# A change to a kernel

A Trainium2 kernel in raw Bass. Each change is traced through the code before it is run; then its result is given, and at the end why.

## The inputs

From the reference program:

~~~python
kernel_name = 'mk_adj_resnorm_d2_adj_r2_e01957'
_drawn_inputs = setup_inputs
def setup_inputs(seed: int=0):
    np.random.seed(seed)
    _w = jnp.asarray
    def _rec_inputs():
        import jax
        import jax.numpy as jnp
        _gk = jax.random.key(seed)
        x = -0.0002928 + 1 * jax.random.normal(jax.random.fold_in(_gk, 1), (2048, 512), jnp.float32)
        _a = jax.random.bernoulli(jax.random.fold_in(_gk, 2), 0.000976562, (2048, 2048))
        _a = jnp.logical_or(_a, jnp.swapaxes(_a, -1, -2))
        _a = jnp.logical_or(_a, jnp.eye(2048, dtype=bool))
        _af = _a.astype(jnp.float32)
        adj = _af
        return (x, adj)
    x, adj = _rec_inputs()
    def _L0_gnn_setup():
        import jax, jax.numpy as jnp
        import numpy as np
        N = 2048
        D_IN = 512
        H = 16
        DH = D_IN // H
        ALPHA = 0.2
        MASK_VAL = -65500.0
        key = jax.random.key(seed)
        ks = jax.random.split(key, 7)
        x = jax.random.normal(ks[0], (N, D_IN), dtype=jnp.float32)
        adj = jax.random.randint(ks[1], (N, N), 0, 2).astype(jnp.float32)
        s = 1.0 / np.sqrt(D_IN)
        W_seq = jax.random.normal(ks[2], (D_IN, D_IN), dtype=jnp.float32) * s
        a1 = jax.random.normal(ks[3], (DH,), dtype=jnp.float32) / np.sqrt(DH)
        a2 = jax.random.normal(ks[4], (DH,), dtype=jnp.float32) / np.sqrt(DH)
        W_out = jax.random.normal(ks[5], (D_IN, D_IN), dtype=jnp.float32) * s
        b_out = jax.random.normal(ks[6], (D_IN,), dtype=jnp.float32) * 0.01
        return {'x': x, 'adj': adj, 'W_seq': W_seq, 'a1': a1, 'a2': a2, 'W_out': W_out, 'b_out': b_out}
    _L0_gnn_all = _L0_gnn_setup()
    _L0_gnn_in = {k: v for k, v in _L0_gnn_all.items() if k in ('W_seq', 'a1', 'a2', 'W_out', 'b_out')}
    del _L0_gnn_all
    def _L1_gnn_setup():
        import jax, jax.numpy as jnp
        import numpy as np
        N = 4096
        IN_FEATURES = 512
        OUT_FEATURES = 512
        key = jax.random.key(seed)
        k_x, k_adj, k_w, k_b = jax.random.split(key, 4)
        x = jax.random.normal(k_x, (N, IN_FEATURES), dtype=jnp.float32)
        adj = jax.random.uniform(k_adj, (N, N), dtype=jnp.float32)
        stdv = 1.0 / np.sqrt(OUT_FEATURES)
        weight = jax.random.uniform(k_w, (IN_FEATURES, OUT_FEATURES), dtype=jnp.float32, minval=-stdv, maxval=stdv)
        bias = jax.random.uniform(k_b, (OUT_FEATURES,), dtype=jnp.float32, minval=-stdv, maxval=stdv)
        return {'x': x, 'adj': adj, 'weight': weight, 'bias': bias}
    _L1_gnn_all = _L1_gnn_setup()
    _L1_gnn_in = {k: v for k, v in _L1_gnn_all.items() if k in ('weight', 'bias')}
    del _L1_gnn_all
    return {'x': x, 'adj': adj, 'L0_gnn_W_seq': _L0_gnn_in['W_seq'], 'L0_gnn_a1': _L0_gnn_in['a1'], 'L0_gnn_a2': _L0_gnn_in['a2'], 'L0_gnn_W_out': _L0_gnn_in['W_out'], 'L0_gnn_b_out': _L0_gnn_in['b_out'], 'L1_gnn_weight': _L1_gnn_in['weight'], 'L1_gnn_bias': _L1_gnn_in['bias']}
def setup_inputs(seed=0):
    import zlib
    import numpy as np
    out = dict(_drawn_inputs(seed))
    spreads = {}
    factors = {'L0_gnn_b_out': 3.896, 'L1_gnn_bias': 3.878}
    for name, (base, spread) in spreads.items():
        noise = np.random.default_rng([zlib.crc32(name.encode()), seed]).standard_normal(out[name].shape)
        drawn = base * np.exp(spread * noise) if base else spread * noise
        out[name] = jnp.asarray(drawn.astype(out[name].dtype))
    for name, factor in factors.items():
        out[name] = (out[name] * factor).astype(out[name].dtype)
    return out
~~~

## The kernel

This version passes the check below. Parts that the changes do not touch are left out, as marked.

~~~python
import concourse.bass as bass
from concourse import mybir
from contextlib import ExitStack
P = 128
N = 2048
D = 512
H = 16
DH = D // H
T = N // P
KC = D // P
HALVES = 2
TH = T // HALVES
NH = N // HALVES
C = DH + 1
CV = 2 * C
CW = 2 * CV
# ... lines 17 to 19 left out
BANK = 512
TB = BANK // CW
# ... lines 22 to 24 left out
UP = 64.0
FP8_ONE = 56
EPS = 1e-5
fp32, fp16, bf16 = mybir.dt.float32, mybir.dt.float16, mybir.dt.bfloat16
fp8, u8, u32 = mybir.dt.float8e4, mybir.dt.uint8, mybir.dt.uint32
ALU = mybir.AluOpType
ACT = mybir.ActivationFunctionType
# ... lines 32 to 38 stand in the diff
            return ctx.enter_context(nc.sbuf_tensor(name, shape, dt))
        def pb(name, shape, dt):
            return ctx.enter_context(nc.psum_tensor(name, shape, dt))
# ... lines 42 to 204 stand in the diff
                for s in range(2):
# ... lines 206 to 240 stand in the diff
            dve.wait_ge(e_step, 1)
            nc.vector.scalar_tensor_tensor(lr[:], tt[:], SLOPE, tt[:], ALU.mult, ALU.max).then_inc(e_step, 1)
# ... lines 243 to 282 stand in the diff
                    for b in range(TH):
# ... lines 284 to 315 stand in the diff
        def sb(name, shape, dt):
            return ctx.enter_context(nc.sbuf_tensor(name, shape, dt))
        def pb(name, shape, dt):
            return ctx.enter_context(nc.psum_tensor(name, shape, dt))
        def sem(name):
            return ctx.enter_context(nc.semaphore(name))
        edge = [sb(f"edge{a}", [P, T, NH], u8) for a in range(2)]
        vcur = [sb(f"vcur{a}", [P, T, CW], fp16) for a in range(2)]
        s1b = [sb(f"s1b{a}", [P, NH], fp32) for a in range(2)]
        s2c = [sb(f"s2c{a}", [P, 2, T], fp32) for a in range(2)]
        tile = sb("tile", [P, T, P], u8)
        esum = [sb(f"esum{a}", [P, TH, CW], fp32) for a in range(2)]
        asum = sb("asum", [P, H, CV], fp32)
        pair = sb("pair", [P, TH, 2, C], fp32)
# ... lines 330 to 337 left out
        pool_passed = sem("pool_passed")
# ... lines 339 to 342 left out
        plain_done = sem("plain_done")
        head_out = sem("head_out")
        plain_out = sem("plain_out")
        joined = sem("joined")
# ... lines 347 to 353 stand in the diff
        @block.sync
        def _(sp):
            def load(it, half, p, first):
                for a in range(2):
                    g = 2 * it + a
                    if not first:
                        sp.wait_ge(masked, NCH * (g - 1))
                    sp.dma_start(s1b[a][:], s1_rows[bass.ds(2 * p + a, 1), bass.ds(half * NH, NH)]
                                 .to_broadcast([P, NH])).then_inc(head_in[a], 16)
                    sp.dma_start(s2c[a][:], S2[:, 2 * p + a, :, :]).then_inc(head_in[a], 16)
                    if not first:
                        sp.wait_ge(head_done, g - 1)
                    sp.dma_start(vcur[a][:], V[:, 2 * p + a, :, :]).then_inc(v_in[a], 16)
                    if a == 0:
                        if not first:
                            sp.wait_ge(plain_done, 3 * it)
                        sp.dma_start(tile[:], adjT[:, it, :, :]).then_inc(tile_in, 16)
            load(0, 0, 0, True)
            with sp.Fori(1, PAIRS) as p:
                load(p, 0, p, False)
            with sp.Fori(0, PAIRS) as p:
                load(p + PAIRS, 1, p, False)
        @block.scalar
        def _(act):
# ... lines 378 to 384 stand in the diff
                                     pe_e[a][:, 2, 0:(TH - 2 * TB) * CW], ACT.Copy).then_inc(head_out, 1)
            def slots(it, first):
                for a in range(2):
                    g = 2 * it + a
# ... lines 389 to 391 left out
                    for c in range(NCH):
                        for j in range(CH * c + CH // 2, CH * (c + 1)):
                            ins = nc.scalar.activation(edge[a][:, j, :].bitcast(fp8), s1b[a][:], ACT.Sigmoid,
                                                       bias=s2c[a][:, 1, j:j + 1], scale=STEEP, saturate=False)
                        ins.then_inc(act_sign, 1)
# ... lines 397 to 403 left out
        def _(dve):
# ... lines 405 to 409 left out
            def slots(it, half, first):
                for a in range(2):
# ... lines 412 to 415 left out
                    def sign(c):
                        for j in range(CH * c, CH * c + CH // 2):
                            ins = nc.vector.tensor_scalar(edge[a][:, j, :], s1b[a][:], s2c[a][:, 0, j:j + 1],
# ... lines 419 to 445 left out
        def _(pe):
            def plain_sum(it, k, first):
# ... lines 448 to 452 left out
                for j in range(T):
                    ins = nc.tensor.matmul(pe_a[k % 2][:, 0:(h1 - h0) * CV], tile[:, j, :].bitcast(fp8),
# ... lines 455 to 457 left out
            def slots(it, first):
                for a in range(2):
# ... lines 460 to 463 left out
                    for c in range(NCH):
                        pe.wait_ge(masked, NCH * g + c + 1).then_inc(pe_passed, 1)
                        for j in range(CH * c, CH * (c + 1)):
                            for i in range(TH):
                                b, o = i // TB, (i % TB) * CW
                                ins = nc.tensor.matmul(pe_e[a][:, b, o:o + CW],
# ... lines 470 to 472 left out
                    ins.then_inc(head_done, 1)
                    for k in ((0,), (1, 2))[a]:
                        plain_sum(it, k, first)
            slots(0, True)
            with pe.Fori(1, ITER) as it:
# ... lines 478 to 490 stand in the diff
                for s in range(2):
                    pool.wait_ge(p_step, 3 * g + s + 1).then_inc(pool_passed, 1)
                    nc.gpsimd.tensor_tensor(hid[:, half * TH:(half + 1) * TH, h, :],
                                            hid[:, half * TH:(half + 1) * TH, h, :], pair[:, :, s, :],
                                            ALU.add).then_inc(p_step, 1)
                pool.wait_ge(p_step, 3 * g + 3)
            def join_plain(t):
                pool.wait_ge(plain_out, 3 * t + 3)
                nc.gpsimd.tensor_tensor(plain[:], asum[:, :, 0:C], asum[:, :, C:CV], ALU.add).then_inc(joined_a, 1)
                pool.wait_ge(joined_a, t + 1).then_inc(pool_passed, 1)
                nc.gpsimd.tensor_tensor(plain[:], plain[:], spread(AB[:, t, 1, :][:, :, None], [P, H, C]),
                                        ALU.mult).then_inc(q_step, 1)
                pool.wait_ge(q_step, 2 * t + 1).then_inc(pool_passed, 1)
                nc.gpsimd.tensor_tensor(hid[:, t], hid[:, t], plain[:], ALU.subtract).then_inc(q_step, 1)
# ... lines 505 to 519 left out
def finish(nc, x, w_out, b_out, w1, b1, out, adjT, hid):
    ctx = ExitStack()
    with ctx:
        def sb(name, shape, dt):
            return ctx.enter_context(nc.sbuf_tensor(name, shape, dt))
        def pb(name, shape, dt):
            return ctx.enter_context(nc.psum_tensor(name, shape, dt))
        def sem(name):
            return ctx.enter_context(nc.semaphore(name))
        wf = [sb(f"wf{m}", [P, KC, D], fp32) for m in range(2)]
        wh = [sb(f"wh_{m}", [P, KC, D], fp16) for m in range(2)]
        wl = [sb(f"wl_{m}", [P, KC, D], fp16) for m in range(2)]
        bias = sb("bias", [P, 2, D], fp32)
        idf = sb("idf2", [P, P], fp32)
# ... lines 534 to 542 left out
        st = sb("st", [P, 2, 6], fp32)
# ... lines 544 to 547 left out
        x1 = sb("x1", [P, T, D], fp32)
# ... lines 549 to 556 left out
        ones_set = sem("ones_set2")
        ident_ready = sem("ident2")
        w_high = sem("w_high2")
        w_split = sem("w_split2")
# ... lines 561 to 577 left out
        x1_ready = sem("x1_ready")
# ... lines 579 to 584 left out
        pool_passed = sem("pool_passed2")
# ... lines 586 to 588 left out
        def over_tiles(eng, slot, ahead=None):
# ... lines 590 to 621 left out
        def _(pool):
            nc.gpsimd.memset(idf[:], 1.0).then_inc(ones_set, 1)
            nc.gpsimd.memset(consts[:, 0:1], EPS).then_inc(ones_set, 1)
            nc.gpsimd.memset(consts[:, 1:2], -0.5).then_inc(ones_set, 1)
            pool.wait_ge(ones_set, 3)
            nc.gpsimd.affine_select(out=idf[:], in_=idf[:], compare_op=ALU.is_equal, fill=0.0, base=0,
                                    pattern=[[-1, P]], channel_multiplier=1).then_inc(ident_ready, 1)
            pool.wait_ge(rec_ready, 1)
            def normalise(t, u):
                nc.gpsimd.tensor_tensor(ht[:, u, :].rearrange("p (h d) -> p h d", h=H), hid[:, t, :, 0:DH],
                                        spread(rec[:, t, :][:, :, None], [P, H, DH]), ALU.mult).then_inc(hid_ready, 1)
            def rstd(n, t, u):
                pool.wait_ge(var_ready, n + t + 1)
                nc.gpsimd.tensor_tensor(ve[:, u], mv[:, u, 1:2], consts[:, 0:1], ALU.add).then_inc(eps_added, 1)
                pool.wait_ge(eps_added, n + t + 1)
                nc.gpsimd.tensor_tensor(rs[:, u], ve[:, u], consts[:, 1:2], ALU.pow).then_inc(rstd_ready, 1)
            def residual(t, u, i, first):
                pool.wait_ge(x_in[u], 16 * i + 16)
                if not first:
                    pool.wait_ge(x1_ready, t - 1)
                pool.wait_ge(y_elu, t + 1)
                nc.gpsimd.tensor_tensor(z[:, u], ye[:, u], xr[:, u], ALU.add).then_inc(z_ready, 1)
                rstd(0, t, u)
            def slot(t, u, i, first):
                pool.wait_ge(turned, t + 1)
                normalise(t + 2, u)
                residual(t, u, i, first)
            for u in range(2):
                normalise(u, u)
            for u in range(2):
                slot(u, u, 0, True)
            with pool.Fori(1, T // 2 - 1) as i:
                for u in range(2):
                    slot(2 * i + u, u, i, False)
            for u in range(2):
                residual(T - 2 + u, u, T // 2 - 1, False)
            def again(t, u, i, first):
                pool.wait_ge(x1_ready, t + 1)
                pool.wait_ge(turned, T + t - 1).then_inc(pool_passed, 1)
                nc.gpsimd.tensor_copy(ht[:, u, :], x1[:, t, :]).then_inc(hid_ready, 1)
            over_tiles(pool, again)
            def second_residual(t, u, i, first):
# ... lines 664 to 666 left out
                nc.gpsimd.tensor_tensor(z[:, u], ye[:, u], x1[:, t, :], ALU.add).then_inc(z_ready, 1)
                rstd(T, t, u)
            over_tiles(pool, second_residual)
        @block.scalar
        def _(act):
            for m in range(2):
                act.wait_ge(w_in, 32)
                nc.scalar.activation(wh[m][:], wf[m][:], ACT.Copy, scale=UP).then_inc(w_high, 1)
            def high(n, t, u, first):
                act.wait_ge(turned, n + t + 1)
                if not first:
                    act.wait_ge(mixed, n + t - 1)
                nc.scalar.activation(th[:, u], pt[u][:], ACT.Copy).then_inc(t_high, 1)
            def elu(t, u, i, first):
                act.wait_ge(y_ready, t + 1)
                nc.scalar.activation(yr[:, u], y[:, u], ACT.Relu, scale=-1.0).then_inc(y_neg, 1)
                act.wait_ge(y_neg, t + 1)
                if not first:
                    act.wait_ge(z_ready, t - 1)
                nc.scalar.activation(ye[:, u], yr[:, u], ACT.Exp, scale=-1.0).then_inc(y_exp, 1)
# ... lines 687 to 716 left out
        def _(dve):
            nc.vector.reciprocal(rec[:], hid[:, :, :, DH]).then_inc(rec_ready, 1)
            for m in range(2):
                dve.wait_ge(w_high, m + 1)
                nc.vector.scalar_tensor_tensor(wl[m][:], wf[m][:], UP, wh[m][:], ALU.mult,
                                               ALU.subtract).then_inc(w_split, 1)
            dve.wait_ge(b_in, 32)
            def low(n, t, u):
                dve.wait_ge(t_high, n + t + 1)
                nc.vector.tensor_tensor(tl[:, u], pt[u][:], th[:, u], ALU.subtract).then_inc(t_split, 1)
            def norm(n, t, u, dst, ready):
                dve.wait_ge(z_ready, n + t + 1)
                nc.vector.bn_stats(st[:, u], z[:, u]).then_inc(stats_ready, 1)
                dve.wait_ge(stats_ready, n + t + 1).then_inc(dve_passed, 1)
                nc.vector.bn_aggr(mv[:, u], st[:, u]).then_inc(var_ready, 1)
                dve.wait_ge(rstd_ready, n + t + 1)
                nc.vector.tensor_scalar(dst, z[:, u], mv[:, u, 0:1], rs[:, u], ALU.subtract,
                                        ALU.mult).then_inc(ready, 1)
            def biased(t, u, first):
                dve.wait_ge(mixed, t + 1)
                if not first:
                    dve.wait_ge(y_elu, t - 1)
                nc.vector.scalar_tensor_tensor(y[:, u], pm[u][:], 1.0 / UP, bias[:, 0, :], ALU.mult,
                                               ALU.add).then_inc(y_ready, 1)
            def elu(t, u):
                dve.wait_ge(y_exp, t + 1)
                nc.vector.tensor_scalar(y[:, u], y[:, u], 0.0, -1.0, ALU.max, ALU.add).then_inc(y_pos, 1)
                dve.wait_ge(y_pos, t + 1)
                nc.vector.tensor_tensor(ye[:, u], y[:, u], ye[:, u], ALU.add).then_inc(y_elu, 1)
# ... lines 746 to 769 stand in the diff
            low(T, 0, 0)
            with dve.Fori(0, T // 2 - 1) as i:
                for u in range(2):
                    low(T, 2 * i + u + 1, 1 - u)
                    s_low(2 * i + u, u)
            low(T, T - 1, 1)
            s_low(T - 2, 0)
            s_low(T - 1, 1)
            def second(t, u, first):
                dve.wait_ge(gathered, t + 1)
                if not first:
                    dve.wait_ge(z_ready, T + t - 1)
                nc.vector.scalar_tensor_tensor(ye[:, u], po[u][:], 1.0 / UP, bias[:, 1, :], ALU.mult,
                                               ALU.add).then_inc(o_step, 1)
            def normed(t, u, i, first):
                if not first:
                    dve.wait_ge(stored[u], 16 * i)
                norm(T, t, u, y[:, u], o_ready)
            second(0, 0, True)
            second(1, 1, True)
            normed(0, 0, 0, True)
            second(2, 0, False)
            normed(1, 1, 0, True)
            with dve.Fori(1, T // 2 - 1) as i:
                for u in range(2):
                    second(2 * i + u + 1, 1 - u, False)
                    normed(2 * i + u, u, i, False)
            second(T - 1, 1, False)
# ... lines 798 to 800 left out
        def _(pe):
            pe.wait_ge(ident_ready, 1)
            def turn(n, t, u, first):
# ... lines 804 to 806 left out
                for k in range(KC):
                    last = nc.tensor.transpose(pt[u][:, k, :], ht[:, u, k * P:(k + 1) * P], idf[:])
                last.then_inc(turned, 1)
            def mix(n, t, u, m, free, first):
# ... lines 811 to 813 left out
                for k in range(KC):
                    for q, (lhs, rhs) in enumerate(((th, wh[m]), (th, wl[m]), (tl, wh[m]))):
                        last = nc.tensor.matmul(pm[u][:], lhs[:, u, k, :], rhs[:, k, :],
# ... lines 817 to 845 left out
            def gather(t, u, i, first):
# ... lines 847 to 849 left out
                for j in range(T):
                    for q, s in enumerate((sh, sl)):
                        last = nc.tensor.matmul(po[u][:], tile[u][:, j, :].bitcast(fp8), s[:, j, :],
                                                start=(j == 0 and q == 0), stop=(j == T - 1 and q == 1))
                last.then_inc(gathered, 1)
# ... lines 855 to 861 stand in the diff
    with ExitStack() as ctx:
        adjT = ctx.enter_context(nc.sbuf_tensor("adjT", [P, T, T, P], u8))
        hid = ctx.enter_context(nc.sbuf_tensor("hid", [P, T, H, C], fp32))
        with ExitStack() as mid:
# ... lines 866 to 872 stand in the diff
        'L1_gnn_weight', 'L1_gnn_bias']
_OUTS = [((2048, 512), 'float32')]
def kernel(**inputs):
# ... lines 876 to 881 left out
    for name in _INS:
        a = _np.ascontiguousarray(inputs[name])
        arrays[f"in_{name}_dram"] = a
        args.append(nc.dram_tensor(f"in_{name}_dram", a.shape, _mybir.dt.from_np(a.dtype), kind="ExternalInput").ap())
    for i, (shape, dtype) in enumerate(_OUTS):
# ... lines 887 to 891 left out
~~~

## The check

Each version is built for the chip and then run in the instruction-level simulator with its race detector on. The run must end, and the outputs must be finite and agree with the reference within bounds. A version can fail by a data race, a semaphore race, a deadlock, NaN or inf, wrong values, a read of memory that it has not written, or a refusal by the build. The simulator fills memory that was never written with NaN and refuses most reads of bytes that still belong to an earlier tile. The race detector takes semaphore waits and drains, with what follows from them, as order. Queue order serves between TensorE's matmuls and transposes, except in the row-tile case below; on another engine it does not order a compute instruction's write after an earlier compute instruction's read, whatever the distance. It also counts as data races, when nothing orders them, two engines on one PSUM bank and 32-partition quadrant, reads included; two matmuls from different row tiles of one tiling mode into one bank and quadrant; and two Pool instructions in which different Q7 cores both read or both write the same 16 partitions, the cores being counted from each operand's start partition. A wait on an engine's compute instruction covers its earlier compute instructions. Most reads of SBUF or PSUM bytes last written under another tensor's name are refused, padding included.

## Change 1, to the kernel above

~~~diff
--- before.py
+++ after.py
@@ -32,7 +32,7 @@
 AX = mybir.AxisListType
 def spread(ap, shape):
     return ap.to_broadcast(shape)
-def project_nodes(nc, x, adj, w, a1, a2, s1_rows, g_rows, adjT, hid, V, AB, S2):
+def project_nodes(nc, x, adj, w, a1, a2, s1_rows, adjT, hid, V, AB, S2):
     ctx = ExitStack()
     with ctx:
         def sb(name, shape, dt):
@@ -42,163 +42,152 @@
         def sem(name):
             return ctx.enter_context(nc.semaphore(name))
         WX = D + 2 * H
-        xt = sb("xt", [P, 2, D], fp32)
         at = sb("at", [P, 2, N], fp32)
+        XB = N // D
+        xt = at[:].rearrange("p u (q d) -> p (u q) d", q=XB)
         ab = sb("ab", [P, 2, N], bf16)
-        xh = sb("xh", [P, 2, KC, P], fp16)
-        xl = sb("xl", [P, 2, KC, P], fp16)
+        parts = hid[:].rearrange("p t h c -> p (t h c)").bitcast(fp16)[:, 0:2 * T * D].rearrange(
+            "p (w t k n) -> p w t k n", w=2, t=T, k=KC)
+        xh, xl = parts[:, 0], parts[:, 1]
         wf = sb("wf", [P, KC, WX], fp32)
         wp = sb("wp", [P, H, DH], fp32)
         wh = sb("wh", [P, KC, WX], fp16)
         wl = sb("wl", [P, KC, WX], fp16)
         av = sb("av", [P, 2, DH], fp32)
-        seq = hid[:].rearrange("p t h c -> p (t h c)")[:, 0:T * D].rearrange("p (t d) -> p t d", t=T)
         sc = sb("sc", [P, T, 2, H], fp32)
-        srow = at[0:2 * H, 0, :]
+        srow = ab[0:2 * H, :, :].rearrange("p u n -> p (u n)").bitcast(fp32)
         gmx = sb("gmx", [2 * H, 1], fp32)
-        G = sb("G", [P, H], fp32)
+        grow = sb("grow", [1, 2 * H], fp32)
+        ones = sb("ones", [1, P], fp32)
+        G = sb("G", [P, 2 * H], fp32)
         tt = sb("tt", [P, T, H], fp32)
         lr = sb("lr", [P, T, H], fp32)
         ea = sb("ea", [P, 2, T, H], fp32)
         F = sb("F", [P, 2, T, H], fp32)
-        vt = wf[:].rearrange("p k n -> p (k n)")[:, 0:2 * T * CV].rearrange("p (u t a c) -> p u t a c", u=2, t=T, a=2)
+        vt = wf[:].rearrange("p k n -> p (k n)")[:, 0:2 * H * CV].rearrange("p (u h a c) -> p u h a c", u=2, h=H, a=2)
         idf = sb("idf", [P, P], fp32)
         idb = sb("idb", [P, P], bf16)
         pxt = [pb(f"pxt{u}", [P, KC, P], fp32) for u in range(2)]
         psq = [pb(f"psq{u}", [P, D], fp32) for u in range(2)]
         psc = [pb(f"psc{u}", [P, 2 * H], fp32) for u in range(2)]
         pat = [pb(f"pat{u}", [P, TH, P], bf16) for u in range(2)]
+        rows = [psq[0][0:2 * H, :], psq[1][0:2 * H, :],
+                pxt[0][0:2 * H].rearrange("h a b -> h (a b)"), pxt[1][0:2 * H].rearrange("h a b -> h (a b)")]
         w_loaded = sem("w_loaded")
         a_loaded = sem("a_loaded")
         x_loaded = [sem(f"x_loaded{u}") for u in range(2)]
         adj_loaded = [sem(f"adj_loaded{u}") for u in range(2)]
         ones_set = sem("ones_set")
         ident_ready = sem("ident_ready")
+        w_prod = sem("w_prod")
         w_step = sem("w_step")
         w_high = sem("w_high")
         w_split = sem("w_split")
-        adj_cast = sem("adj_cast")
         x_turned = sem("x_turned")
         x_high = sem("x_high")
         x_split = sem("x_split")
-        adj_turned = sem("adj_turned")
-        adj_out = sem("adj_out")
-        projected = sem("projected")
-        seq_out = sem("seq_out")
+        scored = sem("scored")
         score_out = sem("score_out")
         score_turned = sem("score_turned")
         row_out = sem("row_out")
         row_max = sem("row_max")
+        max_turned = sem("max_turned")
+        max_row = sem("max_row")
+        max_spread = sem("max_spread")
+        g_ready = sem("g_ready")
         row_stored = sem("row_stored")
-        g_stored = sem("g_stored")
-        g_loaded = sem("g_loaded")
         e_step = sem("e_step")
         exp_in = sem("exp_in")
         exp_out = sem("exp_out")
-        pos_scaled = sem("pos_scaled")
-        neg_scaled = sem("neg_scaled")
+        cast_low = sem("cast_low")
+        cast_high = sem("cast_high")
+        adj_turned = sem("adj_turned")
+        adj_out = sem("adj_out")
+        projected = sem("projected")
+        scaled = sem("scaled")
         v_high = sem("v_high")
         v_split = sem("v_split")
-        passed = sem("passed_a")
+        pool_passed = sem("pool_passed_a")
+        BODY = 2 * XB
         block = ctx.enter_context(nc.Block())
         @block.sync
         def _(sp):
             sp.dma_start(wf[:, :, 0:D], w.rearrange("(k p) n -> p k n", p=P)).then_inc(w_loaded, 16)
             sp.dma_start(av[:, 0, :], a1[None, :].to_broadcast([P, DH])).then_inc(a_loaded, 16)
             sp.dma_start(av[:, 1, :], a2[None, :].to_broadcast([P, DH])).then_inc(a_loaded, 16)
+            for b in range(T // XB):
+                u = b % 2
+                if b >= 2:
+                    sp.wait_ge(x_turned, XB * (b - 1))
+                sp.dma_start(xt[:, u * XB:(u + 1) * XB, :],
+                             x[b * XB:(b + 1) * XB, :, :].rearrange("q p d -> p q d")).then_inc(x_loaded[u], 16)
             def load(t, u, first):
-                if not first:
-                    sp.wait_ge(x_turned, t - 1)
-                sp.dma_start(xt[:, u, :], x[t, :, :]).then_inc(x_loaded[u], 16)
-                if not first:
-                    sp.wait_ge(adj_cast, t - 1)
+                if first:
+                    sp.wait_ge(x_turned, T - XB * (1 - u))
+                else:
+                    sp.wait_ge(cast_low, t - 1)
+                    sp.wait_ge(cast_high, t - 1)
                 sp.dma_start(at[:, u, :], adj[t, :, :]).then_inc(adj_loaded[u], 16)
             for u in range(2):
                 load(u, u, True)
             with sp.Fori(1, T // 2) as i:
                 for u in range(2):
                     load(2 * i + u, u, False)
-            sp.wait_ge(row_out, 4)
-            sp.dma_start(s1_rows[:, :], srow[0:H, :]).then_inc(row_stored, 16)
-            sp.wait_ge(row_max, 1)
-            sp.dma_start(g_rows[:, :], gmx[H:2 * H, :]).then_inc(g_stored, 16)
-            sp.wait_ge(g_stored, 16)
-            sp.dma_start(G[:, :], g_rows.rearrange("h o -> o h").to_broadcast([P, H])).then_inc(g_loaded, 16)
             sp.wait_ge(row_stored, 16)
         @block.gpsimd
         def _(pool):
             nc.gpsimd.memset(idf[:], 1.0).then_inc(ones_set, 1)
             nc.gpsimd.memset(idb[:], 1.0).then_inc(ones_set, 1)
-            pool.wait_ge(ones_set, 2)
+            nc.gpsimd.memset(ones[:], 1.0).then_inc(ones_set, 1)
+            pool.wait_ge(ones_set, 3)
             for m in (idf, idb):
                 nc.gpsimd.affine_select(out=m[:], in_=m[:], compare_op=ALU.is_equal, fill=0.0, base=0,
                                         pattern=[[-1, P]], channel_multiplier=1).then_inc(ident_ready, 1)
+            pool.wait_ge(row_out, 4)
+            pool.wait_ge(row_max, 1)
+            pool.wait_ge(row_stored, 16)
             def cast(t, u, i, first):
                 pool.wait_ge(adj_loaded[u], 16 * i + 16)
                 if not first:
-                    pool.wait_ge(adj_turned, 2 * t - 2).then_inc(passed, 1)
-                nc.gpsimd.tensor_copy(ab[:, u, :], at[:, u, :]).then_inc(adj_cast, 1)
+                    pool.wait_ge(adj_turned, 2 * t - 2).then_inc(pool_passed, 1)
+                nc.gpsimd.tensor_copy(ab[:, u, NH:N], at[:, u, NH:N]).then_inc(cast_high, 1)
             for u in range(2):
                 cast(u, u, 0, True)
             with pool.Fori(1, T // 2) as i:
                 for u in range(2):
                     cast(2 * i + u, u, i, False)
-            pool.wait_ge(exp_out, 2)
-            pool.wait_ge(seq_out, T)
-            def scale(h, u, first):
-                if not first:
-                    pool.wait_ge(v_split, h - 1)
-                nc.gpsimd.tensor_tensor(vt[:, u, :, 0, 0:DH], seq[:, :, bass.ds(h * DH, DH)],
-                                        spread(F[:, 0, :, bass.ds(h, 1)], [P, T, DH]), ALU.mult).then_inc(pos_scaled, 1)
-            for u in range(2):
-                scale(u, u, True)
-            with pool.Fori(1, H // 2) as i:
-                for u in range(2):
-                    scale(2 * i + u, u, False)
         @block.scalar
         def _(act):
             act.wait_ge(w_step, 2 * KC)
             nc.scalar.activation(wh[:], wf[:], ACT.Copy, scale=UP).then_inc(w_high, 1)
-            def evict_seq(t, u):
-                act.wait_ge(projected, t + 1)
-                nc.scalar.activation(seq[:, t, :], psq[u][:], ACT.Copy).then_inc(seq_out, 1)
-            def slot(t, u, first, second):
-                act.wait_ge(x_turned, t + 1)
-                if not first and not second:
-                    act.wait_ge(projected, t - 1)
-                nc.scalar.activation(xh[:, u], pxt[u][:], ACT.Copy).then_inc(x_high, 1)
-                for f in range(2):
-                    act.wait_ge(adj_turned, 2 * t + f + 1)
-                    nc.scalar.activation(adjT[:, t, f * TH:(f + 1) * TH, :], pat[f][:], ACT.Copy,
-                                         scale=float(FP8_ONE)).then_inc(adj_out, 1)
-                if not first:
-                    evict_seq(t - 1, 1 - u)
-            slot(0, 0, True, False)
-            slot(1, 1, False, True)
-            with act.Fori(1, T // 2) as i:
-                for u in range(2):
-                    slot(2 * i + u, u, False, False)
-            evict_seq(T - 1, 1)
-            act.wait_ge(adj_cast, T)
+            with act.Fori(0, T // BODY) as i:
+                for v in range(BODY):
+                    t = BODY * i + v
+                    act.wait_ge(x_turned, t + 1)
+                    nc.scalar.activation(xh[:, t], pxt[v % 2][:], ACT.Copy).then_inc(x_high, 1)
             for b in range(4):
                 act.wait_ge(score_turned, b + 1)
-                nc.scalar.activation(srow[:, b * BANK:(b + 1) * BANK], (psq + psc)[b][0:2 * H, :] if b < 2 else
-                                     pxt[b - 2][0:2 * H].rearrange("h a b -> h (a b)"), ACT.Copy).then_inc(row_out, 1)
+                nc.scalar.activation(srow[:, b * BANK:(b + 1) * BANK], rows[b], ACT.Copy).then_inc(row_out, 1)
+            act.dma_start(s1_rows[:, :], srow[0:H, :]).then_inc(row_stored, 16)
             act.wait_ge(exp_in, 1)
             nc.scalar.activation(F[:, 0], tt[:], ACT.Exp).then_inc(exp_out, 1)
             nc.scalar.activation(F[:, 1], tt[:], ACT.Exp, scale=SLOPE).then_inc(exp_out, 1)
             act.wait_ge(e_step, 4)
             nc.scalar.activation(ea[:], ea[:], ACT.Exp).then_inc(exp_out, 1)
-            def high(h, u):
-                act.wait_ge(pos_scaled, h + 1)
-                act.wait_ge(neg_scaled, 2 * h + 2)
-                nc.scalar.activation(V[:, h, :, 0:CV], vt[:, u].rearrange("p t a c -> p t (a c)"),
-                                     ACT.Copy).then_inc(v_high, 1)
-            with act.Fori(0, H // 2) as i:
-                for u in range(2):
-                    high(2 * i + u, u)
+            with act.Fori(0, T // 2) as i:
+                for u in range(2):
+                    t = 2 * i + u
+                    act.wait_ge(scaled, 2 * t + 2)
+                    nc.scalar.activation(V[:, :, t, 0:CV], vt[:, u].rearrange("p h a c -> p h (a c)"),
+                                         ACT.Copy).then_inc(v_high, 1)
+                    for f in range(2):
+                        act.wait_ge(adj_turned, 2 * t + f + 1)
+                        nc.scalar.activation(adjT[:, t, f * TH:(f + 1) * TH, :], pat[f][:], ACT.Copy,
+                                             scale=float(FP8_ONE)).then_inc(adj_out, 1)
         @block.vector
         def _(dve):
+            nc.vector.memset(G[:, 0:1], 0.0).then_inc(x_split, 2)
+            nc.vector.memset(G[:, 1:2], 0.0).then_inc(score_out, 2)
             dve.wait_ge(w_loaded, 16)
             dve.wait_ge(a_loaded, 32)
             for k in range(KC):
@@ -206,35 +195,33 @@
                     if k or s:
                         dve.wait_ge(w_step, 2 * k + s)
                     nc.vector.tensor_tensor(wp[:], wf[:, k, 0:D].rearrange("p (h d) -> p h d", h=H),
-                                            spread(av[:, s:s + 1, :], [P, H, DH]), ALU.mult).then_inc(score_out, 1)
-                    dve.wait_ge(score_out, 2 * k + s + 1)
+                                            spread(av[:, s:s + 1, :], [P, H, DH]), ALU.mult).then_inc(w_prod, 1)
+                    dve.wait_ge(w_prod, 2 * k + s + 1)
                     nc.vector.tensor_reduce(wf[:, k, D + s * H:D + (s + 1) * H], wp[:], AX.X,
                                             ALU.add).then_inc(w_step, 1)
             dve.wait_ge(w_high, 1)
             nc.vector.scalar_tensor_tensor(wl[:], wf[:], UP, wh[:], ALU.mult, ALU.subtract).then_inc(w_split, 1)
-            scored = 2 * KC
-            def evict_scores(t, u):
-                dve.wait_ge(projected, t + 1)
-                nc.vector.tensor_scalar(sc[:, t].rearrange("p s h -> p (s h)"), psc[u][:], 1.0 / UP, None,
-                                        ALU.mult).then_inc(score_out, 1)
-            def slot(t, u, first):
-                dve.wait_ge(x_high, t + 1)
-                nc.vector.tensor_tensor(xl[:, u], pxt[u][:], xh[:, u], ALU.subtract).then_inc(x_split, 1)
-                if not first:
-                    evict_scores(t - 1, 1 - u)
-            slot(0, 0, True)
-            slot(1, 1, False)
-            with dve.Fori(1, T // 2) as i:
-                for u in range(2):
-                    slot(2 * i + u, u, False)
-            evict_scores(T - 1, 1)
-            dve.wait_ge(score_out, scored + T)
+            with dve.Fori(0, T // BODY) as i:
+                for v in range(BODY):
+                    t = BODY * i + v
+                    dve.wait_ge(x_high, t + 1)
+                    nc.vector.tensor_tensor(xl[:, t], pxt[v % 2][:], xh[:, t], ALU.subtract).then_inc(x_split, 1)
+                for v in range(BODY):
+                    t = BODY * i + v
+                    dve.wait_ge(scored, t + 1)
+                    nc.vector.tensor_scalar(sc[:, t].rearrange("p s h -> p (s h)"), psc[v % 2][:], 1.0 / UP, None,
+                                            ALU.mult).then_inc(score_out, 1)
+            dve.wait_ge(row_out, 4)
+            nc.vector.tensor_reduce(gmx[:], srow, AX.X, ALU.max).then_inc(row_max, 1)
+            dve.wait_ge(max_turned, 1)
+            nc.vector.tensor_copy(grow[:], psc[0][0:1, :]).then_inc(max_row, 1)
+            dve.wait_ge(score_out, 2 + T)
             nc.vector.tensor_scalar(S2[:, :, 0, :], sc[:, :, 1, :].rearrange("p t h -> p h t"), -1.0, None, ALU.mult)
             nc.vector.tensor_scalar(S2[:, :, 1, :], sc[:, :, 1, :].rearrange("p t h -> p h t"), STEEP, None, ALU.mult)
-            dve.wait_ge(row_out, 4)
-            nc.vector.tensor_reduce(gmx[:], srow, AX.X, ALU.max).then_inc(row_max, 1)
-            dve.wait_ge(g_loaded, 16)
-            g = spread(G[:, None, :], [P, T, H])
+            dve.wait_ge(max_spread, 1)
+            nc.vector.tensor_copy(G[:], psc[1][:]).then_inc(g_ready, 1)
+            dve.wait_ge(g_ready, 1)
+            g = spread(G[:, None, H:2 * H], [P, T, H])
             nc.vector.tensor_tensor(tt[:], sc[:, :, 1, :], g, ALU.subtract).then_inc(exp_in, 1)
             dve.wait_ge(exp_out, 2)
             nc.vector.tensor_tensor(tt[:], sc[:, :, 0, :], g, ALU.add).then_inc(e_step, 1)
@@ -243,40 +230,80 @@
             dve.wait_ge(e_step, 2)
             nc.vector.tensor_tensor(ea[:, 0], tt[:], lr[:], ALU.subtract).then_inc(e_step, 1)
             nc.vector.scalar_tensor_tensor(ea[:, 1], tt[:], SLOPE, lr[:], ALU.mult, ALU.subtract).then_inc(e_step, 1)
+            dve.wait_ge(row_stored, 16)
+            def low(t, u):
+                dve.wait_ge(v_high, t + 1)
+                nc.vector.tensor_tensor(V[:, :, t, CV:CW], vt[:, u].rearrange("p h a c -> p h (a c)"),
+                                        V[:, :, t, 0:CV], ALU.subtract).then_inc(v_split, 1)
+            def slot(t, u, i, first, second):
+                dve.wait_ge(adj_loaded[u], 16 * i + 16)
+                if not first and not second:
+                    dve.wait_ge(adj_turned, 2 * t - 2)
+                nc.vector.tensor_copy(ab[:, u, 0:NH], at[:, u, 0:NH]).then_inc(cast_low, 1)
+                if not first:
+                    low(t - 1, 1 - u)
+                dve.wait_ge(projected, t + 1)
+                if not first and not second:
+                    dve.wait_ge(v_split, t - 1)
+                nc.vector.tensor_tensor(vt[:, u, :, :, 0:DH],
+                                        spread(psq[u][:].rearrange("p (h d) -> p h d", h=H)[:, :, None, :],
+                                               [P, H, 2, DH]),
+                                        spread(F[:, :, t, :].rearrange("p a h -> p h a")[:, :, :, None],
+                                               [P, H, 2, DH]), ALU.mult).then_inc(scaled, 1)
+                nc.vector.tensor_scalar(vt[:, u, :, :, DH], F[:, :, t, :].rearrange("p a h -> p h a"), UP, None,
+                                        ALU.mult).then_inc(scaled, 1)
+            slot(0, 0, 0, True, False)
+            slot(1, 1, 0, False, True)
             dve.wait_ge(exp_out, 3)
-            nc.vector.tensor_scalar(AB[:, :, 0, :], ea[:, 0], 1.0, None, ALU.mult)
+            nc.vector.tensor_copy(AB[:, :, 0, :], ea[:, 0])
             nc.vector.tensor_scalar(AB[:, :, 1, :], ea[:, 1], -1.0, None, ALU.mult)
-            dve.wait_ge(seq_out, T)
-            def weigh(h, u, first):
-                if not first:
-                    dve.wait_ge(v_split, h - 1)
-                nc.vector.tensor_tensor(vt[:, u, :, 1, 0:DH], seq[:, :, bass.ds(h * DH, DH)],
-                                        spread(F[:, 1, :, bass.ds(h, 1)], [P, T, DH]), ALU.mult).then_inc(neg_scaled, 1)
-                nc.vector.tensor_scalar(vt[:, u, :, :, DH].rearrange("p t a -> p a t"), F[:, :, :, h], UP, None,
-                                        ALU.mult).then_inc(neg_scaled, 1)
-            def low(h, u):
-                dve.wait_ge(v_high, h + 1)
-                nc.vector.tensor_tensor(V[:, h, :, CV:CW], vt[:, u].rearrange("p t a c -> p t (a c)"),
-                                        V[:, h, :, 0:CV], ALU.subtract).then_inc(v_split, 1)
-            weigh(0, 0, True)
-            weigh(1, 1, True)
-            low(0, 0)
-            with dve.Fori(1, H // 2) as i:
-                for u in range(2):
-                    weigh(2 * i + u, u, False)
-                    low(2 * i + u - 1, 1 - u)
-            low(H - 1, 1)
+            with dve.Fori(1, T // 2) as i:
+                for u in range(2):
+                    slot(2 * i + u, u, i, False, False)
+            low(T - 1, 1)
         @block.tensor
         def _(pe):
+            PARTS = ((xh, wh), (xh, wl), (xl, wh))
             pe.wait_ge(ident_ready, 2)
-            def slot(t, u, i, first, very_first):
-                pe.wait_ge(x_loaded[u], 16 * i + 16)
-                if not first:
-                    pe.wait_ge(x_split, t - 1)
+            with pe.Fori(0, T // BODY) as i:
+                for v in range(BODY):
+                    t = BODY * i + v
+                    if v % XB == 0:
+                        pe.wait_ge(x_loaded[v // XB], 16 * i + 16)
+                    pe.wait_ge(x_split, t + 1)
+                    for k in range(KC):
+                        last = nc.tensor.transpose(pxt[v % 2][:, k, :], xt[:, v, k * P:(k + 1) * P], idf[:])
+                    last.then_inc(x_turned, 1)
+                pe.wait_ge(w_split, 1)
+                for v in range(BODY):
+                    t = BODY * i + v
+                    pe.wait_ge(x_split, t + 3)
+                    pe.wait_ge(score_out, t + 1)
+                    for k in range(KC):
+                        for m, (lhs, rhs) in enumerate(PARTS):
+                            last = nc.tensor.matmul(psc[v % 2][:], lhs[:, t, k, :], rhs[:, k, D:WX],
+                                                    start=(k == 0 and m == 0), stop=(k == KC - 1 and m == 2))
+                    last.then_inc(scored, 1)
+            for t in range(T):
+                pe.wait_ge(score_out, t + 3)
+                ins = nc.tensor.transpose(rows[t // 4][:, (t % 4) * P:(t % 4 + 1) * P],
+                                          sc[:, t].rearrange("p s h -> p (s h)"), idf[:])
+                if t % 4 == 3:
+                    ins.then_inc(score_turned, 1)
+            pe.wait_ge(row_max, 1)
+            nc.tensor.transpose(psc[0][0:1, :], gmx[:], idf[0:2 * H, 0:2 * H]).then_inc(max_turned, 1)
+            pe.wait_ge(max_row, 1)
+            nc.tensor.matmul(psc[1][:], ones[:], grow[:], start=True, stop=True).then_inc(max_spread, 1)
+            def slot(t, u, first, very_first):
+                if not first:
+                    pe.wait_ge(scaled, 2 * t - 2)
                 for k in range(KC):
-                    last = nc.tensor.transpose(pxt[u][:, k, :], xt[:, u, k * P:(k + 1) * P], idf[:])
-                last.then_inc(x_turned, 1)
-                pe.wait_ge(adj_cast, t + 1)
+                    for m, (lhs, rhs) in enumerate(PARTS):
+                        last = nc.tensor.matmul(psq[u][:], lhs[:, t, k, :], rhs[:, k, 0:D],
+                                                start=(k == 0 and m == 0), stop=(k == KC - 1 and m == 2))
+                last.then_inc(projected, 1)
+                pe.wait_ge(cast_low, t + 1)
+                pe.wait_ge(cast_high, t + 1)
                 for f in range(2):
                     if not very_first:
                         pe.wait_ge(adj_out, 2 * t + f - 1)
@@ -284,32 +311,11 @@
                         c = (f * TH + b) * P
                         last = nc.tensor.transpose(pat[f][:, b, :], ab[:, u, c:c + P], idb[:])
                     last.then_inc(adj_turned, 1)
-                pe.wait_ge(x_split, t + 1)
-                if very_first:
-                    pe.wait_ge(w_split, 1)
-                if not first:
-                    pe.wait_ge(seq_out, t - 1)
-                    pe.wait_ge(score_out, 2 * KC + t - 1)
-                for k in range(KC):
-                    for m, (lhs, rhs) in enumerate(((xh, wh), (xh, wl), (xl, wh))):
-                        st, en = k == 0 and m == 0, k == KC - 1 and m == 2
-                        nc.tensor.matmul(psq[u][:], lhs[:, u, k, :], rhs[:, k, 0:D], start=st, stop=en)
-                        last = nc.tensor.matmul(psc[u][:], lhs[:, u, k, :], rhs[:, k, D:WX], start=st, stop=en)
-                last.then_inc(projected, 1)
-            slot(0, 0, 0, True, True)
-            slot(1, 1, 0, True, False)
+            slot(0, 0, True, True)
+            slot(1, 1, True, False)
             with pe.Fori(1, T // 2) as i:
                 for u in range(2):
-                    slot(2 * i + u, u, i, False, False)
-            pe.wait_ge(score_out, 2 * KC + T)
-            pe.wait_ge(seq_out, T)
-            for t in range(T):
-                bank = (psq[0][0:2 * H, :], psq[1][0:2 * H, :], pxt[0][0:2 * H].rearrange("h a b -> h (a b)"),
-                        pxt[1][0:2 * H].rearrange("h a b -> h (a b)"))[t // 4]
-                ins = nc.tensor.transpose(bank[:, (t % 4) * P:(t % 4 + 1) * P],
-                                          sc[:, t].rearrange("p s h -> p (s h)"), idf[:])
-                if t % 4 == 3:
-                    ins.then_inc(score_turned, 1)
+                    slot(2 * i + u, u, False, False)
 def attend(nc, s1_rows, adjT, V, AB, S2, hid):
     ctx = ExitStack()
     with ctx:
@@ -347,7 +353,6 @@
         joined_a = sem("joined_a")
         p_step = sem("p_step")
         q_step = sem("q_step")
-        cleared = sem("cleared")
         ITER = HALVES * PAIRS
         assert ITER == T
         block = ctx.enter_context(nc.Block())
@@ -378,7 +383,7 @@
             def evict(g, a, first):
                 act.wait_ge(head_done, g + 1)
                 if not first:
-                    act.wait_ge(joined, g - 1)
+                    act.wait_ge(joined, g)
                 nc.scalar.activation(esum[a][:, 0:2 * TB, :].rearrange("p (b t) c -> p b (t c)", b=2),
                                      pe_e[a][:, 0:2, 0:TB * CW], ACT.Copy).then_inc(head_out, 1)
                 nc.scalar.activation(esum[a][:, 2 * TB:TH, :].rearrange("p t c -> p (t c)"),
@@ -478,13 +483,13 @@
                 slots(it, False)
         @block.gpsimd
         def _(pool):
-            nc.gpsimd.memset(hid[:], 0.0).then_inc(cleared, 1)
-            pool.wait_ge(cleared, 1)
+            nc.gpsimd.memset(hid[:], 0.0).then_inc(joined, 1)
+            pool.wait_ge(joined, 1)
             def join(g, half, h, a):
                 pool.wait_ge(head_out, 2 * g + 2)
                 nc.gpsimd.tensor_tensor(pair[:].rearrange("p t s c -> p t (s c)"), esum[a][:, :, 0:CV],
                                         esum[a][:, :, CV:CW], ALU.add).then_inc(joined, 1)
-                pool.wait_ge(joined, g + 1).then_inc(pool_passed, 1)
+                pool.wait_ge(joined, g + 2).then_inc(pool_passed, 1)
                 nc.gpsimd.tensor_tensor(pair[:], pair[:],
                                         spread(AB[:, half * TH:(half + 1) * TH, :, bass.ds(h, 1)],
                                                [P, TH, 2, C]), ALU.mult).then_inc(p_step, 1)
@@ -746,24 +751,24 @@
             low(0, 0, 0)
             low(0, 1, 1)
             biased(0, 0, True)
-            elu(0, 0)
             low(0, 2, 0)
             biased(1, 1, True)
-            elu(1, 1)
-            norm(0, 0, 0, x1[:, 0, :], x1_ready)
+            elu(0, 0)
             with dve.Fori(1, T // 2 - 1) as i:
                 for u in range(2):
                     t = 2 * i + u
                     low(0, t + 1, 1 - u)
                     biased(t, u, False)
-                    elu(t, u)
-                    norm(0, t - 1, 1 - u, x1[:, t - 1, :], x1_ready)
+                    elu(t - 1, 1 - u)
+                    norm(0, t - 2, u, x1[:, t - 2, :], x1_ready)
             low(0, T - 1, 1)
             for t in (T - 2, T - 1):
                 biased(t, t % 2, False)
-                elu(t, t % 2)
-                norm(0, t - 1, 1 - t % 2, x1[:, t - 1, :], x1_ready)
-            norm(0, T - 1, 1, x1[:, T - 1, :], x1_ready)
+                elu(t - 1, 1 - t % 2)
+                norm(0, t - 2, t % 2, x1[:, t - 2, :], x1_ready)
+            elu(T - 1, 1)
+            for t in (T - 2, T - 1):
+                norm(0, t, t % 2, x1[:, t, :], x1_ready)
             def s_low(t, u):
                 dve.wait_ge(s_high, t + 1)
                 nc.vector.tensor_tensor(sl[:, t, :], pm[u][:], sh[:, t, :], ALU.subtract).then_inc(s_split, 1)
@@ -855,7 +860,6 @@
             over_tiles(pe, gather)
 def gat_gcn(nc, x, adj, w_seq, a1, a2, w_out, b_out, w1, b1, out):
     s1_rows = nc.dram_tensor("s1_rows", [H, N], fp32, kind="Internal").ap()
-    g_rows = nc.dram_tensor("g_rows", [H, 1], fp32, kind="Internal").ap()
     x_t = x.rearrange("(t p) d -> t p d", p=P)
     adj_t = adj.rearrange("(t p) n -> t p n", p=P)
     out_t = out.rearrange("(t p) d -> t p d", p=P)
@@ -866,7 +870,7 @@
             AB = mid.enter_context(nc.sbuf_tensor("AB", [P, T, 2, H], fp32))
             S2 = mid.enter_context(nc.sbuf_tensor("S2", [P, H, 2, T], fp32))
             V = mid.enter_context(nc.sbuf_tensor("V", [P, H, T, CW], fp16))
-            project_nodes(nc, x_t, adj_t, w_seq, a1, a2, s1_rows, g_rows, adjT, hid, V, AB, S2)
+            project_nodes(nc, x_t, adj_t, w_seq, a1, a2, s1_rows, adjT, hid, V, AB, S2)
             attend(nc, s1_rows, adjT, V, AB, S2, hid)
         finish(nc, x_t, w_out, b_out, w1, b1, out_t, adjT, hid)
 _INS = ['x', 'adj', 'L0_gnn_W_seq', 'L0_gnn_a1', 'L0_gnn_a2', 'L0_gnn_W_out', 'L0_gnn_b_out',
~~~

### Trace

1. Hunks in order.
 - `project_nodes` header: `g_rows` dropped.
 - Allocations: `xt` becomes a view of `at`, `xh`/`xl` fp16 views of `hid`, `srow` a view of `ab`, `vt` a view of `wf`; new `grow`, `ones`, wider `G`; new `rows` list over `psq` and `pxt`; new semaphores, `BODY`.
 - Sync: x blocks of 4 tiles, adjacency loads later, the row store removed.
 - Pool: three gates, then half casts. ACT: splits, rows, the s1 store, exps, V.
 - DVE: two seed memsets, splits, scores, G, weighting. PE: transposes, scores, max broadcast, projection.
 - `attend`: `cleared` folded into `joined`. `finish`: DVE order of `elu` and `norm`. `gat_gcn`: `g_rows` gone.

2. Shapes: T=16, KC=4, H=16, C=33, CV=66, XB=4, BODY=8. `hid` holds 16*16*33=8448 fp32, so 16896 fp16; the views use 2*16*512=16384. `vt` uses 2*16*66=2112 of KC*WX=2176 columns of `wf`. `srow` is 4096 bf16 = 2048 fp32 on 32 partitions. All fit, and each view stays under one tensor name.

3. Can the shared x buffer be overwritten early? Block 2 waits `x_turned` 4 and replaces slots 0..3, which tiles 0..3 read. Block 3 waits 8. The first adjacency loads wait 12 and 16, so tiles 8..11 and 12..15 are already turned. PE waits `x_loaded[v // XB]` at 16*i+16, one DMA per value: 16 on trip 0, 32 on trip 1. No early overwrite.

4. Seeds: `x_split` and `score_out` start at 2 from memsets on `G`, a compute increment of 2 where the Trainium skill's overview speaks of 1 for compute semaphores; whether a builder refuses 2 is not shown. Transpose t waits `x_split` t+1: t=0 and 1 pass on the seed, t=2 needs 3, the split of tile 0 which last used `pxt[0]`; t=8 needs 9, the split of tile 6. Score t waits t+3, its own split: 18 at t=15. Score t also waits `score_out` t+1, the eviction of t-2. These counts are right. The later full write of `G` follows `max_spread`, which follows those waits on PE.

5. Row transposes: tile t waits `score_out` t+3, so its score is evicted. `rows[2]` and `rows[3]` are `pxt` banks, whose last reads are covered by `x_split` 18. ACT reads each row bank after `score_turned` b+1, while PE writes the next bank. Sound.

6. The s1 store. Old code, on sync: `sp.wait_ge(row_out, 4)` and then the DMA from `srow[0:H, :]`. That wait left with the removed block. New code on ACT:
 `act.wait_ge(score_turned, b + 1)`
 `nc.scalar.activation(srow[:, b * BANK:(b + 1) * BANK], rows[b], ACT.Copy).then_inc(row_out, 1)`
 four times, then at once
 `act.dma_start(s1_rows[:, :], srow[0:H, :]).then_inc(row_stored, 16)`.
 Question: does anything order the DMA's read of `srow` after the four ACT writes? ACT's last wait before the DMA is `score_turned` 4, which is raised by PE before activation b=3 begins. That wait says PE wrote `rows[3]`, not that ACT wrote `srow`. Nothing on PE's path to it waits for `row_out` either.

7. Could queue order on ACT supply it? The Trainium skill's PSUM page says the sequencer waits only for earlier instructions to be dispatched to the engine, not completed. Its DMA page places HWDGE issue on the sequencer, with any wait done before dispatch, and the DMA runs on separate SDMA engines. So the descriptor can be issued while columns 1536..2047, and even earlier ones, are still being written. The check's detector takes waits and drains as order; neither stands between the activation and the DMA. `row_out` 4 is awaited by DVE (`dve.wait_ge(row_out, 4)`) and Pool, but neither result gates the DMA. The write of `srow` partitions 0..15 and the DMA's read of them are unordered on every schedule. The bytes in `ab` had no earlier writer.

8. Remaining overwrites of `srow`: Pool waits `row_stored` 16 before casting into `ab`; DVE waits `row_stored` 16 before its half and did the max itself, with `row_max` chained through `max_turned`. Those are covered.

9. Global max: PE transposes `gmx` [32,1] into `psc[0][0:1]` after `row_max`; `psc[0]` was evicted (`score_out` 18). DVE copies to `grow`, PE multiplies `ones` [1,128] by it into `psc[1]`, DVE copies to `G` and waits `g_ready`. `ones` precedes `ident_ready` 2 through `ones_set` 3. Columns 16..31 are the score-two maxima, as before.

10. Projection: PE at t waits `scaled` 2t-2: t=2 needs 2, and the read of `psq[0]` by tile 0 raised 1. PE first writes `psq[0]` after `row_max`, so ACT's read of row 0 is over. `vt[u]` is rewritten after `v_split` t-1, which covers tile t-2's low part, itself after `v_high`. `wf`'s reads end with `w_split`, which PE awaited before scoring. At t=15, `low(14)` needs `v_high` 15, whose `scaled` 30 is already raised. No cycle: `cast_low` t+1 is raised before DVE waits `projected` t+1, and PE projects t before it waits for casts.

11. `joined`: the memset raises 1, join g then waits g+2, and ACT's evict g waits g, which is joins 0..g-2. The old count was shifted by one correctly. Other users in left-out lines are not judged.

12. `finish`: at trip t DVE runs `biased(t)`, `elu(t-1)`, `norm(t-2)`. `biased(t)` needs `y_elu` t-1, raised in the previous trip. Pool's residual t-1 needs `x1_ready` t-2, raised at trip t-1. The tail ends with norms 14 and 15. Counts close on the printed lines; ACT's loop order is not printed.

13. Weighing: the one open access is the store of `srow` from the ACT queue, with its completion wait lost. It does not depend on timing for a detector that follows waits. It is met early, before the adjacency casts. Stale or unwritten data in `s1_rows` would be a consequence of the same gap. The forecast is a data race between ACT's copies into `srow` and the DMA that reads it.

Verdict before the run: it fails with a data race (chance of passing: 13 in 100).

### Result

The version failed with a data race.

~~~text
RaceCondition: Single-core race (core 0)
READ(ab) without proper synchronization with prior op WRITE(ab) which is Activation instruction #18, but this READ is only synchronized with Activation instructions through #17. The current op is SDMA packets on HWDGE queue of Activation (qActDynamicHW) engines 0,1,2,3,4,5,6,7,8,9,10,11,12,13,14,15 (#0 on engine 0).
Prior Instruction I-231 : ACT Activation wait:S[score_turned]>=1 out=[dt.float32@ab_set:[[2048, 32], [1, 512]]] in=[dt.float32@psq0_set:[[512, 32], [1, 512]], 0, 1, 0] func=ActivationFunctionType.Copy  update:S[row_out]++1
Current Instruction I-238 : ACT DMACopy out=[dt.float32@s1_rows_set:[[2048, 16], [1, 2048]]] in=[dt.float32@ab_set:[[2048, 16], [1, 2048]]] queue=qActDynamicHW mode=Copy oob_is_err=True cce_op=AluOpType.bypass single_packet=False ant_dge_precooked=True  update:S[row_stored]+=16
~~~

## Trying a fix

Step 6 found it: the `s1_rows` DMA (I-238) reads `ab` before I-231, the first `row_out` write, is ordered; ACT needs `row_out` 4. A deadlock, missed by step 12, is mended too: `low(0, 3)` precedes `norm(0)`, which Pool's `rstd(0)` awaits before `normalise(3)`.

~~~diff
--- before.py
+++ after.py
@@ -169,4 +169,5 @@
                 act.wait_ge(score_turned, b + 1)
                 nc.scalar.activation(srow[:, b * BANK:(b + 1) * BANK], rows[b], ACT.Copy).then_inc(row_out, 1)
+            act.wait_ge(row_out, 4)
             act.dma_start(s1_rows[:, :], srow[0:H, :]).then_inc(row_stored, 16)
             act.wait_ge(exp_in, 1)
@@ -758,15 +759,15 @@
                 for u in range(2):
                     t = 2 * i + u
+                    norm(0, t - 2, u, x1[:, t - 2, :], x1_ready)
                     low(0, t + 1, 1 - u)
                     biased(t, u, False)
                     elu(t - 1, 1 - u)
-                    norm(0, t - 2, u, x1[:, t - 2, :], x1_ready)
+            norm(0, T - 4, 0, x1[:, T - 4, :], x1_ready)
             low(0, T - 1, 1)
             for t in (T - 2, T - 1):
                 biased(t, t % 2, False)
                 elu(t - 1, 1 - t % 2)
-                norm(0, t - 2, t % 2, x1[:, t - 2, :], x1_ready)
             elu(T - 1, 1)
-            for t in (T - 2, T - 1):
+            for t in (T - 3, T - 2, T - 1):
                 norm(0, t, t % 2, x1[:, t, :], x1_ready)
             def s_low(t, u):
~~~

Four copies raise `row_out` to 4 without needing the DMA, so ACT's wait closes the race and cannot block. In `finish`, `norm(t - 2)` needs only `elu(t - 2)` from the previous trip, and now releases Pool before `low(t + 1)`; the delayed `elu` remains, and every tile is normalised once. The remaining risk is the left-out ACT and PE order in `finish`, or another fault after the early race. A pass is likely. Chance of passing: 83 in 100.

The patched version passed the check.

The run confirms the patched version; it was not run on a chip. The added wait cures the race and gives up ACT's freedom to run on before its copies finish. The reorder in `finish` returns `norm` ahead of `low`. No run tested it alone or showed the deadlock, a reading that rests on PE's left-out wait. "needs only `elu(t - 2)`" is too narrow: `residual` also waits for `x_in` and `x1_ready`.

## Why change 1 failed

Before the change, `sp.wait_ge(row_out, 4)` on the sync queue protected the store; the queue that issues the DMA needs a wait that follows from those completions, on `row_out` itself or on a count that another engine raises after waiting for it, or a drain of the engine. By the rules in step 7, a chip could store stale `s1_rows`; the failing version was not run there.

The trace in hindsight. Step 12 is not safe where it says that the counts close on the printed lines. At t=2 the failing version runs `low(0, 3, 1)` before `norm(0, 0, 0, ...)`. That `low` needs `t_high` 4, hence `turned` 4. Pool reaches `normalise(3, 1)` only in `slot(1, ...)`, after `rstd(0, 0, 0)` has waited for `var_ready` 1 from that `norm`. If PE's transpose of tile 3 waits for its `normalise`, as is likely on lines not printed, this is a deadlock in `finish`. The old order ran `norm(0, ...)` before that `low`, and the patched version does so again. No run shows the deadlock: the first run stopped at the race, and the second had both edits. For the race, steps 6 and 7 decided it. Step 4's doubt about an increment of 2 is settled for the check, which the patched version passes with it. Step 11 left other users of `joined`, and step 12 ACT's loop order, to unprinted lines.

To carry over. When a DMA moves to the queue of the engine that writes its source, check that an order after that engine's writes came along: a wait on its own completion count, a wait on a count raised after such a wait, or a drain of the engine. A wait on the producer of the engine's input does not cover its output.
